# A change to a kernel

A Trainium2 kernel in raw Bass. Each change is traced through the code before it is run; then its result is given, and at the end why.

## The inputs

From the reference program:

~~~python
kernel_name = 'mk_gnn_resnorm_d1_gnn_r8_579c97'
_drawn_inputs = setup_inputs
def setup_inputs(seed: int=0):
    np.random.seed(seed)
    _w = jnp.asarray
    def _rec_inputs():
        import jax
        import jax.numpy as jnp
        _gk = jax.random.key(seed)
        x = -0.0001006 + 1 * jax.random.normal(jax.random.fold_in(_gk, 1), (6250, 96), jnp.float32)
        _s = jax.random.randint(jax.random.fold_in(_gk, 2), (50000,), 0, 6250, jnp.int32)
        _d = jax.random.randint(jax.random.fold_in(_gk, 3), (50000,), 0, 6250, jnp.int32)
        _loop = jnp.arange(6250, dtype=jnp.int32)
        src = jnp.concatenate([_s, _d, _loop])
        dst = jnp.concatenate([_d, _s, _loop])
        _o = jnp.argsort(dst, stable=True)
        src = src[_o]
        dst = dst[_o]
        return (x, src, dst)
    x, src, dst = _rec_inputs()
    def _L0_gnn_setup():
        import jax, jax.numpy as jnp
        import numpy as np
        N_NODES = 6250
        N_EDGES = 100000
        D_MODEL = 96
        HEADS = 4
        key = jax.random.key(seed)
        ks = jax.random.split(key, 6)
        scale = 1.0 / np.sqrt(D_MODEL)
        return {'embeds': jax.random.normal(ks[0], (N_NODES, D_MODEL), dtype=jnp.float32), 'qW': jax.random.normal(ks[1], (D_MODEL, D_MODEL), dtype=jnp.float32) * scale, 'kW': jax.random.normal(ks[2], (D_MODEL, D_MODEL), dtype=jnp.float32) * scale, 'vW': jax.random.normal(ks[3], (D_MODEL, D_MODEL), dtype=jnp.float32) * scale, 'rows': jax.random.randint(ks[4], (N_EDGES,), 0, N_NODES, dtype=jnp.int32), 'cols': jax.random.randint(ks[5], (N_EDGES,), 0, N_NODES, dtype=jnp.int32)}
    _L0_gnn_all = _L0_gnn_setup()
    _L0_gnn_in = {k: v for k, v in _L0_gnn_all.items() if k in ('qW', 'kW', 'vW')}
    del _L0_gnn_all
    return {'x': x, 'src': src, 'dst': dst, 'L0_gnn_qW': _L0_gnn_in['qW'], 'L0_gnn_kW': _L0_gnn_in['kW'], 'L0_gnn_vW': _L0_gnn_in['vW']}
def setup_inputs(seed=0):
    import zlib
    import numpy as np
    out = dict(_drawn_inputs(seed))
    spreads = {}
    factors = {}
    for name, (base, spread) in spreads.items():
        noise = np.random.default_rng([zlib.crc32(name.encode()), seed]).standard_normal(out[name].shape)
        drawn = base * np.exp(spread * noise) if base else spread * noise
        out[name] = jnp.asarray(drawn.astype(out[name].dtype))
    for name, factor in factors.items():
        out[name] = (out[name] * factor).astype(out[name].dtype)
    return out
~~~

## The kernel

This version passes the check below. Parts that the changes do not touch are left out, as marked.

~~~python
import concourse.bass as bass
from concourse import mybir
from contextlib import ExitStack
def gnn(nc, x, src, dst, qW, kW, vW, out):
    f32, i32, u16 = mybir.dt.float32, mybir.dt.int32, mybir.dt.uint16
    f16, bf16 = mybir.dt.float16, mybir.dt.bfloat16
    ALU = mybir.AluOpType
    ACT = mybir.ActivationFunctionType
    AX = mybir.AxisListType
    P = 128
    N, D = x.shape
    E = src.shape[0]
    HEADS = 4
    DH = D // HEADS
    NB = (N + P - 1) // P
    LASTB = N - (NB - 1) * P
    EP, EC = 125, E // 125
    assert EP * EC == E
    RW = D + HEADS
    U = 5
    R = 8
    SU = 10
    EARLY = 6
    KD = 3
    L = 7
    GC = [140, 200, 240, 270]
    G = len(GC)
    assert sum(GC) == EC and all(c % SU == 0 for c in GC)
    GT = [-(-((EP * c + NB * (P - 1)) // P) // U) * U for c in GC]
    PATTERN = [(1,) * R, (1, 1, 1, 0) * 2, (1, 1, 1, 0) * 2]
    SHARE = [(1, 2, 1, 1, 1, 2, 2, 2, 2, 2)] * (G - 1)
# ... lines 32 to 35 left out
    NT, NBT = T0[G], B0[G]
    CMAX, TMAX = max(GC), max(GT)
    assert TMAX + 1 <= 512 and P * TMAX < 1 << 16
    PC = 7
    NPC = NB // PC
    assert NPC * PC == NB
    LCH = [[(t, min(t + P, GT[g])) for t in range(0, GT[g], P)] for g in range(G)]
    PLAN = []
    def plan_iters(m, count):
        end = m + count
        looped = min(max(m, R), end)
        reps = max(0, min(end, NBT - L) - looped) // R
        PLAN.append(("iters", m, 0, [None] * (looped - m)))
        PLAN.append(("loop", looped, reps, 0, 0, (0,) * R))
        PLAN.append(("iters", looped + reps * R, 0, [None] * (end - looped - reps * R)))
        return end
# ... lines 52 to 66 left out
    def plan():
        RANK = ("mark", "tally0", "tally1", "tally2", "count", "place0", "place1", "place2", "own")
# ... lines 69 to 102 left out
    kv_dram = nc.dram_tensor("kv_table", [NB * P, 2 * D], f32).ap()
    loc_dram = nc.dram_tensor("loc_rows", [NT, P], bf16).ap()
    with ExitStack() as ctx:
        def sb(name, shape, dt):
            return ctx.enter_context(nc.sbuf_tensor(name, shape, dt))
        def pb(name, shape, dt):
            return ctx.enter_context(nc.psum_tensor(name, shape, dt))
        def sem(name):
            return ctx.enter_context(nc.semaphore(name))
# ... lines 112 to 117 left out
        part_f = sb("part_f", [P, 1], f32)
        part1_f = sb("part1_f", [P, 1], f32)
        ident_f = sb("ident_f", [P, P], f32)
        ident_bf = sb("ident_bf", [P, P], bf16)
        tri_h = sb("tri_h", [P, P], f16)
        ones_h = sb("ones_h", [P, P], f16)
        ident_h = sb("ident_h", [P, P], f16)
        w_all = sb("w_all", [D, 3 * D], f32)
        xlast = sb("xlast", [P, D], f32)
        q3 = sb("q3", [P, 3, NB, D], bf16)
        acc = sb("acc", [P, NB, RW], f32)
        src_i = sb("src_i", [EP, EC], i32)
        dst_i = sb("dst_i", [EP, EC], i32)
        tmp_i = sb("tmp_i", [EP, CMAX], i32)
        bin_u = sb("bin_u", [EP, CMAX], u16)
        pay_a = sb("pay_a", [EP, EC], f16)
# ... lines 134 to 147 left out
        after = sb("after", [P, TMAX], f16)
        firstp = sb("firstp", [P, NB], f32)
        endp = sb("endp", [P, NB], f32)
        LW = P * SU
# ... lines 152 to 161 left out
        loc_s = sb("loc_s", [P, TMAX], bf16)
        loc_t = sb("loc_t", [P, 4, P], bf16)
        blk_s = sb("blk_s", [1, NT], i32)
        idx = sb("idx", [P, R, U], i32)
        kv = sb("kv", [P, R, U, 2 * D], f32)
        loc_b = sb("loc_b", [P, R, U * P], bf16)
        onehT = sb("onehT", [P, 4, U * P], bf16)
        oneh = sb("oneh", [P, 2, U, P], f32)
        prod = sb("prod", [P, 2, U * D], f32)
        score = sb("score", [P, 2, U * HEADS], f32)
        clipped = sb("clipped", [P, 2, U * HEADS], f32)
        wv = sb("wv", [P, 2, U, RW], f32)
        den = sb("den", [P, NB, HEADS], f32)
        mean = sb("mean", [P, NPC, PC], f32)
        var = sb("var", [P, NPC, PC], f32)
        std = sb("std", [P, NPC, PC], f32)
        inv = sb("inv", [P, NPC, PC], f32)
        kv_m = kv[:, :, :, :].rearrange("p r u d -> p (r u d)")
        loc_m = loc_b[:, :, :].rearrange("p r e -> p (r e)").bitcast(f32)
        CH = PC * D
        stg = kv_m[:, 0:3 * 3 * CH].rearrange("p (i b d) -> p i b d", i=3, d=3 * D)
        xc = loc_m[:, 0:2 * CH].rearrange("p (i b d) -> p i b d", i=2, d=D)
        xT = [m[0:D, a:a + PC * P].rearrange("p (b n) -> p b n", n=P)
              for m, a in ((loc_m, 2 * CH), (kv_m, 3 * 3 * CH))]
        def end_bufs(memory, first):
            return [memory[:, i * CH:(i + 1) * CH].rearrange("p (b d) -> p b d", d=D)
                    for i in range(first, first + NPC)]
        xe = end_bufs(steps_m[:, 0:2 * NPC * CH].bitcast(f32), 0)
        cent = end_bufs(place_m[:, 0:2 * NPC * CH].bitcast(f32), 0)
        yout = end_bufs(kv_m, 0)
        sq = [kv_m[:, i * CH:(i + 1) * CH].rearrange("p (b d) -> p b d", d=D) for i in (NPC, NPC + 1, NPC + 2)]
        ps_a = pb("ps_a", [P, 512], f32)
        ps_b = pb("ps_b", [P, 512], f32)
        ps_t = [pb(f"ps_t{i}", [P, 512], f32) for i in range(2)]
        ps_q = [pb(f"ps_q{i}", [P, 512], f32) for i in range(2)]
        ps_r = [pb(f"ps_r{i}", [P, 512], f32) for i in range(2)]
        ps_p = ps_r + ps_t
        s_x = [sem("s_x0"), sem("s_x1")]
        s_xe = [sem(f"s_xe{i}") for i in range(NPC)]
        s_two = sem("s_two")
        s_sum = sem("s_sum")
        s_mean = sem("s_mean")
        s_vsum = sem("s_vsum")
# ... lines 205 to 208 left out
        s_iota = sem("s_iota")
        s_const = sem("s_const")
        s_xpad = sem("s_xpad")
        s_xt = sem("s_xt")
        s_xtc = sem("s_xtc")
        s_prj = sem("s_prj")
        s_prjc = sem("s_prjc")
        s_kvst = [sem(f"s_kvst{i}") for i in range(3)]
        s_hi = sem("s_hi")
        s_r1 = sem("s_r1")
        s_mid = sem("s_mid")
        s_lo = sem("s_lo")
        s_own = sem("s_own")
        s_mark = sem("s_mark")
        s_tally = sem("s_tally")
        s_cnt = sem("s_cnt")
        s_pre = sem("s_pre")
        s_after = sem("s_after")
# ... lines 227 to 237 left out
        s_locw = sem("s_locw")
        s_locb = [sem(f"s_locb{i}") for i in range(R)]
        s_acc0 = sem("s_acc0")
        s_idx = sem("s_idx")
        s_kv = [sem(f"s_kv{i}") for i in range(R)]
        s_oneT = sem("s_oneT")
        s_ot = sem("s_ot")
        s_one = sem("s_one")
        s_q = sem("s_q")
        s_prod = sem("s_prod")
        s_score = sem("s_score")
        s_clip = sem("s_clip")
        s_exp = sem("s_exp")
        s_wv = sem("s_wv")
        s_res = sem("s_res")
        s_acc = sem("s_acc")
        s_den = sem("s_den")
# ... lines 255 to 262 left out
        s_past = sem("s_past")
        def wait(eng, s, v):
            if not (isinstance(v, int) and v <= 0):
                eng.wait_ge(s, v)
        def follow(eng, tiles, unit, pieces):
            for what in PLAN:
                if what[0] == "piece":
                    if what[1] in pieces:
                        pieces[what[1]](what[2])
                elif what[0] == "sort":
                    sort_stretch(eng, unit, *what[1:4])
                elif what[0] == "iters":
                    _, m0, g, units = what
                    for k, v in enumerate(units):
                        if v is not None and unit:
                            v -= eng is nc.tensor
                        sorts = v is not None and unit and V0[g] <= v < V0[g + 1]
                        tiles(m0 + k, (m0 + k) % R, (g, v, v % 2) if sorts else None)
                elif what[2]:
                    _, m0, reps, g, v0, pattern = what
                    v0 -= eng is nc.tensor
                    with eng.Fori(0, reps, 1) as i:
                        for k in range(R):
                            v = v0 + sum(pattern[:k])
                            sorts = pattern[k] and unit
                            tiles(i * R + (m0 + k), (m0 + k) % R,
                                  (g, i * sum(pattern) + v, v % 2) if sorts else None)
        def sort_stretch(eng, unit, g, v0, v1):
            if not unit:
                return
# ... lines 293 to 300 left out
            for v in range(b, v1):
                unit(g, v, v % 2)
        def there(n):
            return not isinstance(n, int) or 0 <= n < NBT
        def blocks_of(engine, n):
            return nc.values_load_multi_w_load_instructions(
                blk_s[0:1, bass.ds(n * U, U)], engines=[engine], min_val=0, max_val=NB - 1,
                skip_runtime_bounds_check_because="clamped when the table is made")[1]
        block = ctx.enter_context(nc.Block())
        @block.sync
        def _(sp):
            def load_x(i, to, slot_sem):
                n = PC if i < NPC - 1 else PC - 1
                sp.dma_start(to[:, 0:n, :],
                             x[i * PC * P:(i * PC + n) * P, :].rearrange("(b p) d -> p b d", p=P)).then_inc(slot_sem, 16)
# ... lines 316 to 324 left out
            for i in range(NPC):
                if i + 2 < NPC:
                    sp.wait_ge(s_xt, 2 * i + 2)
                    load_x(i + 2, xc[:, i % 2], s_x[i % 2])
                sp.wait_ge(s_prjc, PC * (i + 1))
                sp.dma_start(kv_rows[i], stg[:, i % 3, :, D:3 * D]).then_inc(s_kvst[i % 3], 16)
            written = 0
            for g in range(G):
# ... lines 333 to 338 left out
                def load_rows(n, nm):
                    wait(sp, s_oneT, n - R + 1)
                    sp.dma_start(loc_b[:, nm, :],
                                 loc_dram[bass.ds(n * U, U), :].rearrange("t e -> (t e)").partition_broadcast(P)
                                 ).then_inc(s_locb[nm], 16)
# ... lines 344 to 365 left out
            sp.wait_ge(s_out, 16 * (NPC + 1))
        @block.gpsimd
        def _(pool):
            nc.gpsimd.iota(iota_i[:, :], [[1, TMAX + 1]], base=0, channel_multiplier=0).then_inc(s_iota, 1)
            nc.gpsimd.iota(part_i[:, :], [[1, 1]], base=0, channel_multiplier=1).then_inc(s_iota, 1)
            nc.gpsimd.memset(ones_h[:, :], 1.0).then_inc(s_iota, 1)
            nc.gpsimd.memset(xlast[:, :], 0.0).then_inc(s_xpad, 1)
            nc.gpsimd.memset(acc[:, :, :], 0.0).then_inc(s_acc0, 1)
            for i in range(NPC):
                bs = slice(i * PC, (i + 1) * PC)
                qs = stg[:, i % 3, :, 0:D]
                pool.wait_ge(s_hi, i + 1)
                nc.gpsimd.tensor_tensor(qs, qs, q3[:, 0, bs, :], ALU.subtract).then_inc(s_r1, 1)
                pool.wait_ge(s_mid, i + 1)
                nc.gpsimd.tensor_tensor(q3[:, 2, bs, :], qs, q3[:, 1, bs, :], ALU.subtract).then_inc(s_lo, 1)
            for i in range(3):
                pool.wait_ge(s_kvst[i], 16 * ((NPC - i + 2) // 3))
            pool.wait_ge(s_lo, NPC)
            def tiles(m, mm, sorts):
                n, nm = m + L, (mm + L) % R
                if there(n):
                    pool.wait_ge(s_idx, n + 1)
                    pool.sem_inc(s_past, 1)
                    for u in range(U):
                        nc.gpsimd.indirect_dma_start(
                            kv[:, nm, u, :], None, kv_dram,
                            bass.IndirectOffsetOnAxis(ap=idx[:, nm, u:u + 1], axis=0)).then_inc(s_kv[nm], 16)
            follow(pool, tiles, None, {})
            pool.wait_ge(s_den, 1)
            pool.wait_ge(s_bin, V0[G])
            for i in range(NPC + 2):
                if i < NPC:
                    y = acc[:, i * PC:(i + 1) * PC, 0:D].rearrange("p b (h d) -> p b h d", h=HEADS)
                    nc.gpsimd.tensor_tensor(y, y, den[:, i * PC:(i + 1) * PC, :].unsqueeze(3)
                                            .to_broadcast([P, PC, HEADS, DH]), ALU.mult).then_inc(s_div, 1)
                if i >= 2:
                    j = i - 2
                    pool.wait_ge(s_mean, j + 1)
                    nc.gpsimd.tensor_tensor(cent[j], acc[:, j * PC:(j + 1) * PC, 0:D],
                                            mean[:, j, :].unsqueeze(2).to_broadcast([P, PC, D]),
                                            ALU.subtract).then_inc(s_cent, 1)
        @block.tensor
        def _(pe):
            def transpose_x(i):
                pe.wait_ge(s_x[i % 2], 16 * (i // 2 + 1))
                if i == 0:
                    pe.wait_ge(s_const, 1)
                if i == NPC - 1:
                    pe.wait_ge(s_xl, 16)
                for h, (a, b) in enumerate(((0, 4), (4, PC))):
                    wait(pe, s_xtc, 2 * i + h - 1)
                    for j in range(a, b):
                        xb = xlast[:, :] if i * PC + j == NB - 1 else xc[:, i % 2, j, :]
                        last = nc.tensor.transpose(ps_q[h][0:D, (j - a) * P:(j - a + 1) * P], xb, ident_f[:, :])
                    last.then_inc(s_xt, 1)
            def project(i):
                if i == 0:
                    transpose_x(0)
                if i + 1 < NPC:
                    transpose_x(i + 1)
                for j in range(PC):
                    b = i * PC + j
                    if j == 0 or j == 4:
                        pe.wait_ge(s_xtc, 2 * i + 1 + (j == 4))
                    if j == 0 and i == 0:
                        pe.wait_ge(s_w, 48)
                    wait(pe, s_prjc, b - 3)
                    nc.tensor.matmul(ps_p[b % 4][:, 0:3 * D], xT[i % 2][:, j, :], w_all[:, :],
                                     start=True, stop=True).then_inc(s_prj, 1)
            def tally(g, part):
                C = GC[g]
                steps = steps_m[0:EP, 0:NB * (C + 2)].rearrange("p (b c) -> p b c", b=NB)
                if part == 0:
                    pe.wait_ge(s_mark, g + 1)
                    wait(pe, s_loctc, g)
                for c in range(C // SU * part // 3 * SU, C // SU * (part + 1) // 3 * SU, SU):
                    last = nc.tensor.matmul(ps_a[0:EP, 0:NB * SU], ident_h[0:EP, 0:EP],
                                            steps[:, :, 2 + c:2 + c + SU], start=c == 0, stop=c == C - SU)
                if part == 2:
                    last.then_inc(s_tally, 1)
            def count(g):
                pe.wait_ge(s_cnt, g + 1)
                nc.tensor.matmul(ps_a[:, 0:NB], tri_h[0:EP, :], cnt[:, :], start=True, stop=True)
                nc.tensor.matmul(ps_a[:, 64:64 + NB], ones_h[0:EP, :], cnt[:, :],
                                 start=True, stop=True).then_inc(s_pre, 1)
                pe.wait_ge(s_after, g + 1)
                nc.tensor.matmul(ps_a[:, 0:GT[g]], ones_h[:, :], after[:, 0:GT[g]],
                                 start=True, stop=True).then_inc(s_tab, 1)
            def unit(g, v, vm):
                w = GT[g] + 1
                first = isinstance(v, int) and v == V0[g]
                last = isinstance(v, int) and v == V0[g + 1] - 1
                if first:
                    pe.wait_ge(s_blk, g + 1)
                pe.wait_ge(s_lhs, v + 1)
                wait(pe, s_theta, v + 1 - EARLY)
                for j in range(SU):
                    for ps, lhs in ((ps_a, lhs_a), (ps_b, lhs_b)):
                        mm = nc.tensor.matmul(ps[:, 0:w], lhs[:, vm, :, j], theta[:, vm, j, 0:w],
                                              start=first and j == 0, stop=last and j == SU - 1)
                mm.then_inc(s_bin, 1)
            def unpack(g):
                pe.wait_ge(s_loc, g + 1)
                for k, (a, b) in enumerate(LCH[g]):
                    last = nc.tensor.transpose(ps_a[0:b - a, k * P // 2:(k + 1) * P // 2].bitcast(bf16),
                                               loc_s[:, a:b], ident_bf[:, :])
                last.then_inc(s_loct, 1)
            def tiles(m, mm, sorts):
                n, nm = m + 1, (mm + 1) % R
                if there(n):
                    blks = blocks_of(mybir.EngineType.PE, n)
                    pe.wait_ge(s_oneT, n + 1)
                    wait(pe, s_prod, n - 1)
                    for u in range(U):
                        for i in range(3):
                            last = nc.tensor.matmul(ps_q[nm % 2][:, u * D:(u + 1) * D],
                                                    onehT[:, nm % 4, u * P:(u + 1) * P],
                                                    q3[:, i, bass.ds(blks[u], 1), :].rearrange("p a d -> p (a d)"),
                                                    start=(i == 0), stop=(i == 2))
                    last.then_inc(s_q, 1)
                n, nm = m, mm
                if there(n):
                    wait(pe, s_one, n - 1)
                    for u in range(U):
                        last = nc.tensor.transpose(ps_t[nm % 2][:, u * P // 2:(u + 1) * P // 2].bitcast(bf16),
                                                   onehT[:, nm % 4, u * P:(u + 1) * P], ident_bf[:, :])
                    last.then_inc(s_ot, 1)
                n, nm = m - 1, (mm - 1) % R
                if there(n):
                    pe.wait_ge(s_one, n + 1)
                    pe.wait_ge(s_wv, n + 1)
                    wait(pe, s_acc, U * (n - 1))
                    for u in range(U):
                        last = nc.tensor.matmul(ps_r[nm % 2][:, u * RW:(u + 1) * RW], oneh[:, nm % 2, u, :],
                                                wv[:, nm % 2, u, :], start=True, stop=True)
                    last.then_inc(s_res, 1)
                if sorts:
                    unit(*sorts)
            follow(pe, tiles, unit, {"project": project, "tally0": lambda g: tally(g, 0), "tally1": lambda g: tally(g, 1),
                                    "tally2": lambda g: tally(g, 2), "count": count, "unpack": unpack})
        @block.scalar
        def _(act):
            def copy_xt(i):
                for h, (a, b) in enumerate(((0, 4), (4, PC))):
                    act.wait_ge(s_xt, 2 * i + h + 1)
                    wait(act, s_prj, (i - 2) * PC + b)
                    nc.scalar.activation(xT[i % 2][:, a:b, :].rearrange("p b n -> p (b n)"),
                                         ps_q[h][0:D, 0:(b - a) * P], ACT.Copy).then_inc(s_xtc, 1)
            def project(i):
                if i == 0:
                    copy_xt(0)
                if i + 1 < NPC:
                    copy_xt(i + 1)
                if i >= 3:
                    act.wait_ge(s_lo, i - 2)
                    act.wait_ge(s_kvst[i % 3], 16 * (i // 3))
                for j in range(PC):
                    b = i * PC + j
                    act.wait_ge(s_prj, b + 1)
                    nc.scalar.activation(stg[:, i % 3, j, :], ps_p[b % 4][:, 0:3 * D],
                                         ACT.Copy).then_inc(s_prjc, 1)
                bs = slice(i * PC, (i + 1) * PC)
                act.wait_ge(s_prjc, PC * (i + 1))
                nc.scalar.activation(q3[:, 0, bs, :], stg[:, i % 3, :, 0:D], ACT.Copy).then_inc(s_hi, 1)
                if i:
                    split_mid(i - 1)
                if i == NPC - 1:
                    split_mid(i)
            def split_mid(i):
                act.wait_ge(s_r1, i + 1)
                nc.scalar.activation(q3[:, 1, i * PC:(i + 1) * PC, :], stg[:, i % 3, :, 0:D],
                                     ACT.Copy).then_inc(s_mid, 1)
            def unit(g, v, vm, halves=(0, 1)):
                if isinstance(v, int) and v < EARLY:
                    return
                if isinstance(v, int) and v == max(V0[g], EARLY):
                    act.wait_ge(s_pos, g + 1)
                if 0 in halves:
                    wait(act, s_bin, v - 1)
                    act.sem_inc(s_past, 1)
                w = GT[g] + 1
                for j in range(KD if g == 0 else 0, SU):
                    if j * 2 // SU in halves:
                        last = nc.scalar.activation(theta[:, vm, j, 0:w], iota_f[0:EP, 0:w], ACT.Sign, scale=-1.0,
                                                    bias=pos_t[:, bass.ds(v * SU + j, 1)])
                if 1 in halves:
                    last.then_inc(s_theta, 1)
            def unpack(g):
                w = GT[g] + 1
                act.wait_ge(s_bin, V0[g + 1])
                wait(act, s_sorted, g)
                nc.scalar.activation(cum_a[:, 0:w], ps_a[:, 0:w], ACT.Copy)
                nc.scalar.activation(cum_b[:, 0:w], ps_b[:, 0:w], ACT.Copy).then_inc(s_cum, 1)
                act.wait_ge(s_loct, g + 1)
                if g:
                    act.wait_ge(s_locw, 16 * sum(len(LCH[h]) for h in range(g)))
                for k, (a, b) in enumerate(LCH[g]):
                    last = nc.scalar.activation(loc_t[0:b - a, k, :],
                                                ps_a[0:b - a, k * P // 2:(k + 1) * P // 2].bitcast(bf16), ACT.Copy)
                last.then_inc(s_loctc, 1)
                act.wait_ge(s_sorted, g + 1)
            def tiles(m, mm, sorts):
                n, nm = m, mm
                if there(n):
                    wait(act, s_res, n - 1)
                    act.wait_ge(s_ot, n + 1)
                    nc.scalar.activation(oneh[:, nm % 2, :, :].rearrange("p u n -> p (u n)"),
                                         ps_t[nm % 2][:, 0:U * P // 2].bitcast(bf16), ACT.Copy).then_inc(s_one, 1)
                if sorts:
                    unit(*sorts, halves=(0,))
                if there(n):
                    act.wait_ge(s_clip, n + 1)
                    nc.scalar.activation(wv[:, nm % 2, :, D:RW],
                                         clipped[:, nm % 2, :].rearrange("p (u h) -> p u h", h=HEADS),
                                         ACT.Exp).then_inc(s_exp, 1)
                n, nm = m + L, (mm + L) % R
                if there(n):
                    stage(n, nm)
                if sorts:
                    unit(*sorts, halves=(1,))
            def stage(n, nm):
                wait(act, s_wv, n - R + 1)
                act.sem_inc(s_past, 1)
                nc.scalar.activation(idx[:, nm, :], dst_s[:, bass.ds(n * U, U)], ACT.Copy).then_inc(s_idx, 1)
            follow(act, tiles, unit, {"project": project, "unpack": unpack})
            act.wait_ge(s_wv, NBT)
            for i in range(NPC + 2):
                if i < NPC:
                    act.wait_ge(s_cent, i + 1)
                    wait(act, s_vsum, i - 2)
                    nc.scalar.activation(sq[i % 3], cent[i], ACT.Square).then_inc(s_sq, 1)
                if 1 <= i <= NPC:
                    act.wait_ge(s_var, i)
                    nc.scalar.activation(std[:, i - 1, :], var[:, i - 1, :], ACT.Sqrt).then_inc(s_std, 1)
                if i >= 2:
                    j = i - 2
                    act.wait_ge(s_inv, j + 1)
                    for b in range(PC):
                        last = nc.scalar.activation(yout[j][:, b, :], cent[j][:, b, :], ACT.Copy,
                                                    scale=inv[:, j, b:b + 1])
                    last.then_inc(s_y, 1)
        @block.vector
        def _(dve):
            own = [0]
            def link(ins):
                own[0] += 1
                ins.then_inc(s_own, 1)
                dve.wait_ge(s_own, own[0])
# ... lines 614 to 622 left out
            nc.vector.tensor_scalar(ident_f[:, :], iota_f[:, 0:P], part_f[:, 0:1], None,
                                    ALU.is_equal).then_inc(s_const, 1)
            dve.wait_ge(s_const, 1)
            def group_views(g):
                C = GC[g]
                return (C, steps_m[0:EP, 0:NB * (C + 2)].rearrange("p (b c) -> p b c", b=NB),
                        place_m[0:EP, 0:NB * (C + 2)].rearrange("p (b c) -> p b c", b=NB))
            def mark(g):
# ... lines 631 to 637 left out
                for b in range(NB):
                    last = nc.vector.tensor_scalar(steps[:, b, 2:C + 2], bin_u[:, 0:C], float(b), None, ALU.is_equal)
                last.then_inc(s_mark, 1)
                if g == 0:
                    dve.wait_ge(s_dst, 16)
# ... lines 643 to 675 left out
            def place(g, b0, b1):
                C, steps, pl = group_views(g)
                a, b = b0 * (C + 2), b1 * (C + 2)
                link(nc.vector.tensor_tensor_scan(place_m[0:EP, a:b], steps_m[0:EP, a:b], steps_m[0:EP, a:b],
                                                  0.0 if b0 == 0 else endp[0:EP, b0 - 1:b0], ALU.add, ALU.max))
                link(nc.vector.tensor_tensor(pl[:, b0:b1, 2:C + 2], pl[:, b0:b1, 2:C + 2],
                                             steps[:, b0:b1, 2:C + 2], ALU.mult))
            def own_position(g):
# ... lines 684 to 698 left out
                if g == 0:
                    link(nc.vector.tensor_copy(iota_s[:, :, :],
                                               iota_f[:, 0:P].unsqueeze(2).to_broadcast([P, P, SU])))
            def unit(g, v, vm, between=lambda i: None):
                wait(dve, s_bin, v - 1)
                cols = bass.ds(v * SU, SU)
                def spread(a):
                    return a[:, cols].unsqueeze(1).to_broadcast([EP, P, SU])
                if g == 0:
                    for j in range(SU if isinstance(v, int) and v < EARLY else KD):
                        nc.vector.tensor_scalar(theta[:, vm, j, 0:GT[g] + 1], iota_h[0:EP, 0:GT[g] + 1],
                                                pos_t[:, bass.ds(v * SU + j, 1)], 2.0, ALU.is_le, ALU.mult)
                wait(dve, s_lhs, v)
                nc.vector.tensor_tensor(lhs_1[:, :, :], iota_s[0:EP, :, :], spread(pos_p),
                                        ALU.is_equal).then_inc(s_one_lhs, 1)
                between(0)
                dve.wait_ge(s_one_lhs, v + 1)
                nc.vector.tensor_tensor(lhs_a[:, vm, :, :], lhs_1[:, :, :], spread(pay_a), ALU.mult)
                between(1)
                nc.vector.tensor_tensor(lhs_b[:, vm, :, :], lhs_1[:, :, :], spread(pay_b),
                                        ALU.mult).then_inc(s_lhs, 1)
            s_one_lhs = sem("s_one_lhs")
            def unpack(g):
# ... lines 722 to 728 left out
                nc.vector.tensor_tensor(dif_b[:, 0:T], cum_b[:, 0:T], cum_b[:, 1:T + 1],
                                        ALU.subtract).then_inc(s_loc, 1)
                dve.wait_ge(s_loc, g + 1)
                link(nc.vector.tensor_scalar(dif_b[:, 0:T], dif_b[:, 0:T], 1, None, ALU.logical_shift_right))
# ... lines 733 to 737 left out
            def tiles(m, mm, sorts):
                def add_up(u):
                    n, nm = m - 2, (mm - 2) % R
                    if there(n):
                        wait(dve, s_acc, n * U + u)
                        at = acc[:, bass.ds(blks[u], 1), :].rearrange("p a d -> p (a d)")
                        nc.vector.tensor_tensor(at, at, ps_r[nm % 2][:, u * RW:(u + 1) * RW],
                                                ALU.add).then_inc(s_acc, 1)
                n, nm = m, mm
                if there(n):
                    dve.wait_ge(s_kv[nm], (n - nm) * (16 * U // R) + 16 * U)
                    dve.wait_ge(s_q, n + 1)
                    nc.vector.tensor_tensor(prod[:, nm % 2, :].rearrange("p (u d) -> p u d", u=U),
                                            ps_q[nm % 2][:, 0:U * D].rearrange("p (u d) -> p u d", u=U),
                                            kv[:, nm, :, 0:D], ALU.mult).then_inc(s_prod, 1)
                n, nm = m - 1, (mm - 1) % R
                if there(n):
                    dve.wait_ge(s_exp, n + 1)
                    nc.vector.tensor_tensor(
                        wv[:, nm % 2, :, 0:D].rearrange("p u (h d) -> p u h d", h=HEADS),
                        kv[:, nm, :, D:2 * D].rearrange("p u (h d) -> p u h d", h=HEADS),
                        wv[:, nm % 2, :, D:RW].unsqueeze(3).to_broadcast([P, U, HEADS, DH]),
                        ALU.mult).then_inc(s_wv, 1)
                if there(m - 2):
                    blks = blocks_of(mybir.EngineType.DVE, m - 2)
                    dve.wait_ge(s_res, m - 2 + 1)
                add_up(0)
                n, nm = m, mm
                if there(n):
                    dve.wait_ge(s_prod, n + 1)
                    nc.vector.tensor_reduce(score[:, nm % 2, :],
                                            prod[:, nm % 2, :].rearrange("p (h d) -> p h d", d=DH),
                                            axis=AX.X, op=ALU.add).then_inc(s_score, 1)
                add_up(1)
                n, nm = m + 2, (mm + 2) % R
                if there(n):
                    dve.wait_ge(s_locb[nm], (n - nm) * (16 // R) + 16)
                    wait(dve, s_q, n - 3)
                    wait(dve, s_ot, n - 3)
                    nc.vector.tensor_scalar(onehT[:, nm % 4, :], loc_b[:, nm, :], part1_f[:, 0:1], None,
                                            ALU.is_equal).then_inc(s_oneT, 1)
                n, nm = m, mm
                if there(n):
                    dve.wait_ge(s_score, n + 1)
                    nc.vector.tensor_scalar(clipped[:, nm % 2, :], score[:, nm % 2, :], -10.0, 10.0,
                                            ALU.max, ALU.min).then_inc(s_clip, 1)
                add_up(2)
                if sorts:
                    unit(*sorts, between=lambda i: add_up(3 + i))
                else:
                    add_up(3)
                    add_up(4)
            follow(dve, tiles, unit, {"mark": mark, "count": count, **{f"place{i}": lambda g, i=i: place(g, NB * i // 3, NB * (i + 1) // 3)
                                                    for i in range(3)},
                                      "own": own_position, "unpack": unpack})
            dve.wait_ge(s_acc, NT)
            link(nc.vector.tensor_scalar(den[:, :, :], acc[:, :, D:RW], 1e-8, None, ALU.add))
            nc.vector.reciprocal(den[:, :, :], den[:, :, :]).then_inc(s_den, 1)
            for i in range(NPC + 4):
                if i < NPC:
# ... lines 798 to 803 left out
                    if nx < PC:
                        last = nc.vector.scalar_tensor_tensor(y[:, nx, :], xlast[:, :], 2.0, y[:, nx, :],
                                                              ALU.mult, ALU.add)
                    last.then_inc(s_two, 1)
                j = i - 3
                if 0 <= j < NPC:
                    dve.wait_ge(s_sq, j + 1)
                    nc.vector.tensor_reduce(var[:, j, :], sq[j % 3], axis=AX.X, op=ALU.add).then_inc(s_vsum, 1)
                if i < NPC:
                    dve.wait_ge(s_two, i + 1)
# ... lines 814 to 818 left out
                if i < NPC:
                    dve.wait_ge(s_sum, i + 1)
                    nc.vector.tensor_scalar(mean[:, i, :], mean[:, i, :], 1.0 / D, None, ALU.mult).then_inc(s_mean, 1)
                if i >= 4:
                    dve.wait_ge(s_std, i - 3)
                    nc.vector.reciprocal(inv[:, i - 4, :], std[:, i - 4, :]).then_inc(s_inv, 1)
_INS = ['x', 'src', 'dst', 'L0_gnn_qW', 'L0_gnn_kW', 'L0_gnn_vW']
_OUTS = [((6250, 96), 'float32')]
def kernel(**inputs):
# ... lines 828 to 833 left out
    for name in _INS:
        a = _np.ascontiguousarray(inputs[name])
        arrays[f"in_{name}_dram"] = a
        args.append(nc.dram_tensor(f"in_{name}_dram", a.shape, _mybir.dt.from_np(a.dtype), kind="ExternalInput").ap())
    for i, (shape, dtype) in enumerate(_OUTS):
        dt = _mybir.dt.from_np(_np.dtype(dtype))
        args.append(nc.dram_tensor(f"out_{i}_dram", shape, dt, kind="ExternalOutput").ap())
# ... lines 841 to 845 left out
~~~

## The check

Each version is built for the chip and then run in the instruction-level simulator with its race detector on. The run must end, and the outputs must be finite and agree with the reference within bounds. A version can fail by a data race, a semaphore race, a deadlock, NaN or inf, wrong values, a read of memory that it has not written, or a refusal by the build. The simulator fills memory that was never written with NaN and refuses most reads of bytes that still belong to an earlier tile.

## Change 1, to the kernel above

~~~diff
--- before.py
+++ after.py
@@ -17,7 +17,8 @@
     EP, EC = 125, E // 125
     assert EP * EC == E
     RW = D + HEADS
-    U = 5
+    U = 4
+    QW = D + P
     R = 8
     SU = 10
     EARLY = 6
@@ -124,7 +125,7 @@
         ident_h = sb("ident_h", [P, P], f16)
         w_all = sb("w_all", [D, 3 * D], f32)
         xlast = sb("xlast", [P, D], f32)
-        q3 = sb("q3", [P, 3, NB, D], bf16)
+        qi = sb("qi", [P, NB, QW], f32)
         acc = sb("acc", [P, NB, RW], f32)
         src_i = sb("src_i", [EP, EC], i32)
         dst_i = sb("dst_i", [EP, EC], i32)
@@ -165,7 +166,7 @@
         idx = sb("idx", [P, R, U], i32)
         kv = sb("kv", [P, R, U, 2 * D], f32)
         loc_b = sb("loc_b", [P, R, U * P], bf16)
-        onehT = sb("onehT", [P, 4, U * P], bf16)
+        onehT = sb("onehT", [P, 4, U * P], f32)
         oneh = sb("oneh", [P, 2, U, P], f32)
         prod = sb("prod", [P, 2, U * D], f32)
         score = sb("score", [P, 2, U * HEADS], f32)
@@ -181,21 +182,23 @@
         CH = PC * D
         stg = kv_m[:, 0:3 * 3 * CH].rearrange("p (i b d) -> p i b d", i=3, d=3 * D)
         xc = loc_m[:, 0:2 * CH].rearrange("p (i b d) -> p i b d", i=2, d=D)
-        xT = [m[0:D, a:a + PC * P].rearrange("p (b n) -> p b n", n=P)
-              for m, a in ((loc_m, 2 * CH), (kv_m, 3 * 3 * CH))]
+        onehT_m = onehT[:, :, :].rearrange("p r e -> p (r e)")
+        oneh_m = oneh[:, :, :, :].rearrange("p r u n -> p (r u n)")
+        xT = [m[0:D, 0:PC * P].rearrange("p (b n) -> p b n", n=P) for m in (onehT_m, oneh_m)]
         def end_bufs(memory, first):
             return [memory[:, i * CH:(i + 1) * CH].rearrange("p (b d) -> p b d", d=D)
                     for i in range(first, first + NPC)]
         xe = end_bufs(steps_m[:, 0:2 * NPC * CH].bitcast(f32), 0)
         cent = end_bufs(place_m[:, 0:2 * NPC * CH].bitcast(f32), 0)
         yout = end_bufs(kv_m, 0)
-        sq = [kv_m[:, i * CH:(i + 1) * CH].rearrange("p (b d) -> p b d", d=D) for i in (NPC, NPC + 1, NPC + 2)]
+        sq = [onehT_m[:, i * CH:(i + 1) * CH].rearrange("p (b d) -> p b d", d=D) for i in range(3)]
         ps_a = pb("ps_a", [P, 512], f32)
         ps_b = pb("ps_b", [P, 512], f32)
-        ps_t = [pb(f"ps_t{i}", [P, 512], f32) for i in range(2)]
-        ps_q = [pb(f"ps_q{i}", [P, 512], f32) for i in range(2)]
+        ps_q = [pb(f"ps_q{i}", [P, 2, 512], f32) for i in range(2)]
         ps_r = [pb(f"ps_r{i}", [P, 512], f32) for i in range(2)]
-        ps_p = ps_r + ps_t
+        ps_p = [ps_r[0][:, :], ps_r[1][:, :], ps_q[0][:, 1, :], ps_q[1][:, 1, :]]
+        ps_x = [ps_q[0][:, 0, :], ps_q[1][:, 0, :]]
+        ps_qv = [b[:, :, 0:2 * QW].rearrange("p k (v w) -> p k v w", w=QW) for b in ps_q]
         s_x = [sem("s_x0"), sem("s_x1")]
         s_xe = [sem(f"s_xe{i}") for i in range(NPC)]
         s_two = sem("s_two")
@@ -214,10 +217,8 @@
         s_prj = sem("s_prj")
         s_prjc = sem("s_prjc")
         s_kvst = [sem(f"s_kvst{i}") for i in range(3)]
-        s_hi = sem("s_hi")
-        s_r1 = sem("s_r1")
-        s_mid = sem("s_mid")
-        s_lo = sem("s_lo")
+        s_qi = sem("s_qi")
+        s_eye = sem("s_eye")
         s_own = sem("s_own")
         s_mark = sem("s_mark")
         s_tally = sem("s_tally")
@@ -241,7 +242,6 @@
         s_idx = sem("s_idx")
         s_kv = [sem(f"s_kv{i}") for i in range(R)]
         s_oneT = sem("s_oneT")
-        s_ot = sem("s_ot")
         s_one = sem("s_one")
         s_q = sem("s_q")
         s_prod = sem("s_prod")
@@ -371,16 +371,14 @@
             nc.gpsimd.memset(ones_h[:, :], 1.0).then_inc(s_iota, 1)
             nc.gpsimd.memset(xlast[:, :], 0.0).then_inc(s_xpad, 1)
             nc.gpsimd.memset(acc[:, :, :], 0.0).then_inc(s_acc0, 1)
+            pool.wait_ge(s_const, 1)
+            nc.gpsimd.tensor_copy(qi[:, :, D:QW],
+                                  ident_f[:, :].unsqueeze(1).to_broadcast([P, NB, P])).then_inc(s_eye, 1)
             for i in range(NPC):
-                bs = slice(i * PC, (i + 1) * PC)
-                qs = stg[:, i % 3, :, 0:D]
-                pool.wait_ge(s_hi, i + 1)
-                nc.gpsimd.tensor_tensor(qs, qs, q3[:, 0, bs, :], ALU.subtract).then_inc(s_r1, 1)
-                pool.wait_ge(s_mid, i + 1)
-                nc.gpsimd.tensor_tensor(q3[:, 2, bs, :], qs, q3[:, 1, bs, :], ALU.subtract).then_inc(s_lo, 1)
+                pool.wait_ge(s_prjc, PC * (i + 1))
+                nc.gpsimd.tensor_copy(qi[:, i * PC:(i + 1) * PC, 0:D], stg[:, i % 3, :, 0:D]).then_inc(s_qi, 1)
             for i in range(3):
                 pool.wait_ge(s_kvst[i], 16 * ((NPC - i + 2) // 3))
-            pool.wait_ge(s_lo, NPC)
             def tiles(m, mm, sorts):
                 n, nm = m + L, (mm + L) % R
                 if there(n):
@@ -416,7 +414,7 @@
                     wait(pe, s_xtc, 2 * i + h - 1)
                     for j in range(a, b):
                         xb = xlast[:, :] if i * PC + j == NB - 1 else xc[:, i % 2, j, :]
-                        last = nc.tensor.transpose(ps_q[h][0:D, (j - a) * P:(j - a + 1) * P], xb, ident_f[:, :])
+                        last = nc.tensor.transpose(ps_x[h][0:D, (j - a) * P:(j - a + 1) * P], xb, ident_f[:, :])
                     last.then_inc(s_xt, 1)
             def project(i):
                 if i == 0:
@@ -474,22 +472,18 @@
                 n, nm = m + 1, (mm + 1) % R
                 if there(n):
                     blks = blocks_of(mybir.EngineType.PE, n)
+                    if isinstance(n, int) and n == 0:
+                        pe.wait_ge(s_eye, 1)
+                        pe.wait_ge(s_qi, NPC)
                     pe.wait_ge(s_oneT, n + 1)
                     wait(pe, s_prod, n - 1)
-                    for u in range(U):
-                        for i in range(3):
-                            last = nc.tensor.matmul(ps_q[nm % 2][:, u * D:(u + 1) * D],
-                                                    onehT[:, nm % 4, u * P:(u + 1) * P],
-                                                    q3[:, i, bass.ds(blks[u], 1), :].rearrange("p a d -> p (a d)"),
-                                                    start=(i == 0), stop=(i == 2))
-                    last.then_inc(s_q, 1)
-                n, nm = m, mm
-                if there(n):
                     wait(pe, s_one, n - 1)
                     for u in range(U):
-                        last = nc.tensor.transpose(ps_t[nm % 2][:, u * P // 2:(u + 1) * P // 2].bitcast(bf16),
-                                                   onehT[:, nm % 4, u * P:(u + 1) * P], ident_bf[:, :])
-                    last.then_inc(s_ot, 1)
+                        last = nc.tensor.matmul(ps_qv[nm % 2][:, u // 2, u % 2, :],
+                                                onehT[:, nm % 4, u * P:(u + 1) * P],
+                                                qi[:, bass.ds(blks[u], 1), :].rearrange("p a d -> p (a d)"),
+                                                start=True, stop=True)
+                    last.then_inc(s_q, 1)
                 n, nm = m - 1, (mm - 1) % R
                 if there(n):
                     pe.wait_ge(s_one, n + 1)
@@ -510,31 +504,20 @@
                     act.wait_ge(s_xt, 2 * i + h + 1)
                     wait(act, s_prj, (i - 2) * PC + b)
                     nc.scalar.activation(xT[i % 2][:, a:b, :].rearrange("p b n -> p (b n)"),
-                                         ps_q[h][0:D, 0:(b - a) * P], ACT.Copy).then_inc(s_xtc, 1)
+                                         ps_x[h][0:D, 0:(b - a) * P], ACT.Copy).then_inc(s_xtc, 1)
             def project(i):
                 if i == 0:
                     copy_xt(0)
                 if i + 1 < NPC:
                     copy_xt(i + 1)
                 if i >= 3:
-                    act.wait_ge(s_lo, i - 2)
+                    act.wait_ge(s_qi, i - 2)
                     act.wait_ge(s_kvst[i % 3], 16 * (i // 3))
                 for j in range(PC):
                     b = i * PC + j
                     act.wait_ge(s_prj, b + 1)
                     nc.scalar.activation(stg[:, i % 3, j, :], ps_p[b % 4][:, 0:3 * D],
                                          ACT.Copy).then_inc(s_prjc, 1)
-                bs = slice(i * PC, (i + 1) * PC)
-                act.wait_ge(s_prjc, PC * (i + 1))
-                nc.scalar.activation(q3[:, 0, bs, :], stg[:, i % 3, :, 0:D], ACT.Copy).then_inc(s_hi, 1)
-                if i:
-                    split_mid(i - 1)
-                if i == NPC - 1:
-                    split_mid(i)
-            def split_mid(i):
-                act.wait_ge(s_r1, i + 1)
-                nc.scalar.activation(q3[:, 1, i * PC:(i + 1) * PC, :], stg[:, i % 3, :, 0:D],
-                                     ACT.Copy).then_inc(s_mid, 1)
             def unit(g, v, vm, halves=(0, 1)):
                 if isinstance(v, int) and v < EARLY:
                     return
@@ -568,9 +551,9 @@
                 n, nm = m, mm
                 if there(n):
                     wait(act, s_res, n - 1)
-                    act.wait_ge(s_ot, n + 1)
-                    nc.scalar.activation(oneh[:, nm % 2, :, :].rearrange("p u n -> p (u n)"),
-                                         ps_t[nm % 2][:, 0:U * P // 2].bitcast(bf16), ACT.Copy).then_inc(s_one, 1)
+                    act.wait_ge(s_q, n + 1)
+                    nc.scalar.activation(oneh[:, nm % 2, :, :].rearrange("p (k v) n -> p k v n", v=2),
+                                         ps_qv[nm % 2][:, :, :, D:QW], ACT.Copy).then_inc(s_one, 1)
                 if sorts:
                     unit(*sorts, halves=(0,))
                 if there(n):
@@ -747,9 +730,10 @@
                 if there(n):
                     dve.wait_ge(s_kv[nm], (n - nm) * (16 * U // R) + 16 * U)
                     dve.wait_ge(s_q, n + 1)
-                    nc.vector.tensor_tensor(prod[:, nm % 2, :].rearrange("p (u d) -> p u d", u=U),
-                                            ps_q[nm % 2][:, 0:U * D].rearrange("p (u d) -> p u d", u=U),
-                                            kv[:, nm, :, 0:D], ALU.mult).then_inc(s_prod, 1)
+                    nc.vector.tensor_tensor(prod[:, nm % 2, :].rearrange("p (k v d) -> p k v d", v=2, d=D),
+                                            ps_qv[nm % 2][:, :, :, 0:D],
+                                            kv[:, nm, :, 0:D].rearrange("p (k v) d -> p k v d", v=2),
+                                            ALU.mult).then_inc(s_prod, 1)
                 n, nm = m - 1, (mm - 1) % R
                 if there(n):
                     dve.wait_ge(s_exp, n + 1)
@@ -773,7 +757,6 @@
                 if there(n):
                     dve.wait_ge(s_locb[nm], (n - nm) * (16 // R) + 16)
                     wait(dve, s_q, n - 3)
-                    wait(dve, s_ot, n - 3)
                     nc.vector.tensor_scalar(onehT[:, nm % 4, :], loc_b[:, nm, :], part1_f[:, 0:1], None,
                                             ALU.is_equal).then_inc(s_oneT, 1)
                 n, nm = m, mm
@@ -783,10 +766,9 @@
                                             ALU.max, ALU.min).then_inc(s_clip, 1)
                 add_up(2)
                 if sorts:
-                    unit(*sorts, between=lambda i: add_up(3 + i))
+                    unit(*sorts, between=lambda i: add_up(3) if i == 0 else None)
                 else:
                     add_up(3)
-                    add_up(4)
             follow(dve, tiles, unit, {"mark": mark, "count": count, **{f"place{i}": lambda g, i=i: place(g, NB * i // 3, NB * (i + 1) // 3)
                                                     for i in range(3)},
                                       "own": own_position, "unpack": unpack})
~~~

### Trace

1. The hunks in order.
 - `U = 4`, `QW = D + P` = 224: every U-sized buffer and count.
 - `q3` becomes `qi` [128, 49, 224] f32; `onehT` becomes f32, four slots of 512.
 - `xT` moves to `onehT_m` and `oneh_m`; `sq` moves to `onehT_m`.
 - `ps_t` goes; `ps_q` becomes two tensors of two banks; `ps_p`, `ps_x`, `ps_qv` are views.
 - `s_hi`, `s_r1`, `s_mid`, `s_lo`, `s_ot` go; `s_qi`, `s_eye` come.
 - Pool copies an identity and q into `qi`.
 - PE makes one f32 matmul per u, with no transpose, and waits on `s_prod` and `s_one`.
 - ACT loses the split and reads `oneh` from `ps_qv[..., D:QW]`.
 - DVE reads `ps_qv[..., 0:D]`, drops the `s_ot` wait and calls `add_up` for four u.

2. Counts under U = 4. GT from the formula: the raw counts 186, 244, 283, 313 round up to 188, 244, 284, 316. NT is 1032 and, since every GT divides by 4, there are 258 tiles. TMAX + 1 = 317 ≤ 512 and 128·316 = 40448 < 65536, so the printed assertion holds. The kv wait is `(n - nm) * (16 * U // R) + 16 * U`: n=0 gives 64, n=8 gives 8·8+64 = 128, n=16 gives 192. Four DMAs of 16 give 64 per use, so the counts match. `add_up` makes u = 0..3 on both branches, and `wait(dve, s_acc, n * U + u)` advances by 4 per tile, reaching NT at the end. The plan that orders pieces is left out.

3. PSUM sizes. `ps_a`, `ps_b` and two `ps_r` are four banks; two `ps_q` tensors of 2×512 f32 are four more. The total is eight. Each matmul writes 224 columns at u%2 in bank u//2, so a bank ends at column 448. Each has `start=True, stop=True`; clearing bits for the second leaves the first's data, as the Trainium skill's PSUM page states, and nothing accumulates. These writes are legal.

4. Do the aliases fit? `onehT_m` has 2048 words: xT[0] uses 896 and three `sq` use 2016. `oneh_m` has 1024 words and xT[1] uses 896. `kv_m` has 6144 words; `stg` uses 6048 and `yout` 4704. `loc_m` has 2048 words and `xc` uses 1344. All fit.

5. Can DVE write `onehT` while PE still reads xT[0]? For n=0 DVE executes `dve.wait_ge(s_locb[nm], ...)`. Its DMA is issued by sp after `sp.wait_ge(s_prjc, PC * (i + 1))` for i=6, that is 49. Each `s_prjc` follows ACT's wait on `s_prj`, so all 49 projections have read xT. For xT[1], ACT itself waited on each `s_prj` before its first `oneh` write. At the end `sq` overwrites `onehT` only after ACT waited `s_q` for every tile, hence after PE's last reads. That closes the aliasing.

6. Who fills `qi`? Pool waits `s_const` and writes columns 96:224 for all 49 blocks, then waits `s_prjc` 7, 14, …, 49 and writes 0:96. PE before n=0 waits `s_eye` 1 and `s_qi` 7. ACT's reuse of `stg` slot 0 at i=3 waits `s_qi` 1, and `s_kvst[0]` 16. The removed `s_lo` gating is thereby replaced. Pool reads only SBUF. The last projection reads of `ps_q` precede `s_prjc`, hence `s_qi` 7, hence PE's first gather.

7. Rings. The `onehT` slot for n=4 is rewritten after `wait(dve, s_q, n - 3)` = 1, so tile 0's matmuls are done; no transpose reads it any more. The `ps_q[0]` write for n=2 waits `s_prod` 1 and `s_one` 1, so both readers of tile 0 finished. At n=100 the waits are 99 and 99, at n=257 they are 256 and 256. `oneh` for n waits `s_res` n-1. For deadlock: ACT's `oneh` for tile m-1 needs only `s_q` m and `s_res` m-2, both issued by PE before its iteration m; DVE's prod needs `s_q` m and the gathered rows on `s_kv[nm]`. No cycle appears.

8. Operand shapes. ACT reads [128, 2, 2, 128] and writes the same shape; DVE multiplies [128, 2, 2, 96] with one PSUM input, within the one PSUM tensor that the skill's PSUM page allows VectorE. The f32 lhs and rhs match in dtype. Multiplying the one-hot by [q | identity] gives q and the transposed one-hot, so values are as intended.

9. Space. `qi` is 43904 bytes against 28224 for `q3`, +15680; `onehT` +3072; kv −6144; `loc_b` −2048; `oneh` −1024; prod −768; wv −800; score and clipped −64; idx −32. Growth is roughly 7.9 kB per partition before small GT changes. Several allocations are left out, so the total cannot be formed.

10. Which engines touch a `ps_q` bank between the waits? After tile n, PE does `last.then_inc(s_q, 1)`. ACT does `act.wait_ge(s_q, n + 1)` and reads columns 96:224 and 320:448 of both banks. DVE does `dve.wait_ge(s_q, n + 1)` and reads columns 0:96 and 224:320 of the same two banks. For n=0 both waits are met by the same increment, value 1. Is one read ordered after the other? ACT's instruction waits besides on `s_res` n-1, which concerns tile n-2. DVE's waits on `s_kv[nm]`, a DMA. Neither waits `s_one` nor `s_prod` of the other for tile n. Nothing orders them, for n=0, n=100 or n=257.

11. Does it matter that both only read? The skill's PSUM page says two engines on one bank and quadrant collide at different columns too, and that a ScalarE read against a VectorE read raises `PSUM_COLLISION` and can return wrong data. Both reads cover all 128 partitions, so all four quadrants coincide. Formerly ACT read `ps_t` and DVE read `ps_q`, in different banks; the merge removes that separation. A detector that counts only pairs with a write would not see it.

12. Weighing. The index, ring, alias and semaphore checks close with the quoted waits. The space total stays open. The remaining fault is the pair of unordered reads by ACT and DVE in both banks of `ps_q[nm % 2]`, allowed on every tile from the first. The forecast is a PSUM bank conflict, with doubt over whether the detector treats two reads as one.

Verdict before the run: it fails with a data race (chance of passing: 50 in 100).

### Result

The version failed with a data race.

~~~text
RaceCondition: Single-core race (core 0)
WRITE(kv) without proper synchronization with prior op READ(kv) which is Pool instruction #18, but this WRITE is only synchronized with Pool instructions through #15. The current op is SDMA packets on SWDGE queue 0 (qPoolDynamic) engines 0,1,2,3,4,5,6,7,8,9,10,11,12,13,14,15 (#0 on engine 0).
Prior Instruction I-603 :  PL TensorCopy wait:S[s_prjc]>=49 out=[dt.float32@qi_set+9408:[[10976, 128], [224, 7], [1, 96]]] in=[dt.float32@kv_set:[[6144, 128], [288, 7], [1, 96]]]  update:S[s_qi]++1
Current Instruction I-611 :  PL DMACopy out=[dt.float32@kv_set:[[6144, 128], [1, 192]]] in=[dt.float32@kv_table_set:[[192, 6272], [1, 192]], dt.int32@idx_set:[[32, 128], [1, 1]], R[Pool_last_index_609]] queue=qPoolDynamic mode=Copy oob_is_err=True cce_op=AluOpType.bypass single_packet=False ant_dge_precooked=False  update:S[s_kv0]+=16
~~~

## Trying a fix

The message sets Pool's indirect gather I-611, which writes `kv`, against the earlier Pool copy I-603 (Pool instruction #18), which reads `kv` as `stg`. I-603 waits `s_prjc` 49 and fills `qi` from column 9408 = 42·224, so it is the copy for i = 6. `stg` is a view of `kv_m`.

Before the gathers Pool waits only on `s_kvst` and then `s_idx`. The former proves the stores read `stg`, not that Pool's own last copies did. ACT's last reuse wait, `s_qi` 4, covers four copies, which fits "only through #15", three before #18. Step 6 credits ACT's wait and PE's wait with replacing `s_lo`; neither makes the SWDGE write follow copies 5 to 7.

The change deleted `pool.wait_ge(s_lo, NPC)` without a successor. Pool must wait for `s_qi` 7 before its first gather; there one wait covers every slot.

~~~diff
--- before.py
+++ after.py
@@ -380,4 +380,5 @@
             for i in range(3):
                 pool.wait_ge(s_kvst[i], 16 * ((NPC - i + 2) // 3))
+            pool.wait_ge(s_qi, NPC)
             def tiles(m, mm, sorts):
                 n, nm = m + L, (mm + L) % R
~~~

All seven copies increment `s_qi` ahead of the new wait on the same engine, so it can be met and adds no cycle. Every gather is then issued after the last read of `stg`. No buffer or count changes. The risk is a second fault that the early stop hid: the unordered ACT and DVE reads of one `ps_q` bank in steps 10 and 11 remain, and the gather loop has not yet run. A pass is likely if two reads are not reported. Chance of passing: 80 in 100.

The patched version failed with a data race.

~~~text
PsumBankConflict: PSUM bank conflict (core 0): Activation READ(ps_q0) and the earlier DVE READ(ps_q0) both use PSUM bank 2, partitions 0-31, and nothing orders them: the earlier instruction is DVE instruction #293 and engine Activation is only synchronized with DVE instructions through #291. Two engines may not access one 2048-byte PSUM bank within the same 32-partition quadrant at the same time, reads included and whether or not their bytes overlap (here partitions 0-127 on DVE and 0-127 on Activation): the bank is one single-ported RAM per partition and the hardware does not arbitrate. On trn2 the NEFF runs to completion and NRT reports TRAINIUM_NC_ERROR_TYPE_PSUM_COLLISION (NRT_EXEC_COMPLETED_WITH_ERR, code 1004), a colliding read can return corrupted data and a colliding Activation or DVE write is mostly dropped; measured for every pairing of a PE write, an Activation read or write and a DVE read or write in one block, clean across quadrants and across banks. Order the two with a semaphore wait, or put them on different banks. (neuron-cc's scheduler fences such pairs, in a pass c
~~~

### A second try, on top of the first

The first fault is gone: the new message no longer names `kv`, and the fault it hid, found in steps 10 and 11, now shows. The message, cut at its end, names Activation's read of `ps_q0` against DVE's earlier read, DVE instruction #293; Activation is ordered only through DVE #291.

Both are released by the same `s_q` count: ACT copies `D:QW` into `oneh`, DVE multiplies `0:D` into `prod`. Moving the transposed one-hot from `ps_t` into `ps_qv` put both reads in one bank, here bank 2, and the other banks of `ps_q` share the pattern.

ACT must also wait for `s_prod` n+1. ACT already waits for `s_clip` n+1 in the same iteration, which DVE raises after that product, whereas a wait in DVE on `s_one` would add a new cross-engine dependence.

~~~diff
--- before.py
+++ after.py
@@ -554,4 +554,5 @@
                     wait(act, s_res, n - 1)
                     act.wait_ge(s_q, n + 1)
+                    act.wait_ge(s_prod, n + 1)
                     nc.scalar.activation(oneh[:, nm % 2, :, :].rearrange("p (k v) n -> p k v n", v=2),
                                          ps_qv[nm % 2][:, :, :, D:QW], ACT.Copy).then_inc(s_one, 1)
~~~

DVE's product of tile n needs `s_q` n+1, the gathered rows and DVE's earlier iterations, none of which needs `oneh` of tile n, so the wait closes no cycle. PE already waits for both readers before it rewrites a `ps_q` tensor, so its banks are ordered for all three engines. The half of `unit` that follows in ACT starts later; PE lags it by one unit. A further fault in left-out lines or later code is the main doubt. Chance of passing: 84 in 100.

The patched version passed the check.

The runs confirm both orders together; the second wait was not tested alone, and the patched version was not run on a chip. Both faults are cured. What is given up is the overlap of ACT's and DVE's reads of one tile in `ps_q`; the gather design stays. "Pool waits only on `s_kvst` and then `s_idx`" holds only after the last copy: Pool had already waited on `s_const` and `s_prjc`.

## Why change 1 failed

The deciding rule for `kv` is the Trainium skill's GPSIMD page: a Pool instruction's completion does not hold back the next, and one Q7 core may run ahead of another. So the detector does not take the write of I-611 to follow the read of I-603. `pool.wait_ge(s_lo, NPC)` had given that order.

For `ps_q`, the skill's PSUM page has two reads collide in one bank and quadrant; separate `ps_t` banks had prevented it.

The trace in hindsight. The trace forecast the right outcome, but not the fault that the run met first. Its own fault, the unordered ACT and DVE reads in steps 10 and 11, is real: it showed once the first was mended, which also settles the doubt over two reads in step 12.

Step 6 is false: "The removed `s_lo` gating is thereby replaced". ACT's wait was replaced, Pool's before the gathers was not. So step 12 is false in "The remaining fault is the pair", and in "The index, ring, alias and semaphore checks close", as is step 5's "That closes the aliasing": no step checked the gathers into `kv` against the reads of `stg` in the same memory.

Of step 2's numbers, the raw counts, the last GT, NT, the number of tiles and TMAX are false. The division by P rounds down, so the raw counts are 185, 243, 282 and 312, and GT is 188, 244, 284 and 312. If NT is their sum, it is 1028, which makes 257 tiles, so n=257 in steps 7 and 10 is not a tile. TMAX is 312, and the printed assertion still holds.

Whether the space that step 9 left open suffices is settled, since the patched version was built and passed.

To carry over. When a Pool wait on its own compute instruction is deleted, check whether a DMA that Pool issues later writes memory that the instruction reads, or touches memory that it writes. For the detector, queue order does not make the instruction finish first, so another wait, direct or through another engine, or an explicit drain has to order the two.
